# A change to a kernel

A Trainium2 kernel in raw Bass. Each change is traced through the code before it is run; then its result is given, and at the end why.

## The inputs

From the reference program:

~~~python
kernel_name = 'mk_gnn_ffn_d2_gnn_r32_6ed72a'
~~~

The reference program's inputs, by name, type and shape:

~~~text
x: float32 [3125, 256]
src: int32 [50000]
dst: int32 [50000]
edge_attr_3: float32 [50000, 3]
edge_type_64: int32 [50000]
L0_gnn_query_emb: float32 [256]
L0_gnn_Wq: float32 [256, 256]
L0_gnn_bq: float32 [256]
L0_gnn_Wk: float32 [256, 256]
L0_gnn_bk: float32 [256]
L0_gnn_Wv: float32 [256, 256]
L0_gnn_bv: float32 [256]
L0_gnn_rel_w: float32 [64, 64]
L0_gnn_Wo: float32 [256, 256]
L0_gnn_bo: float32 [256]
L0_gnn_gamma: float32 [256]
L0_gnn_beta: float32 [256]
L0_ffn_attention_mask: float32 [8, 1, 1, 128]
L0_ffn_wr: float32 [256, 1]
L0_ffn_br: float32 [1]
L0_ffn_w1: float32 [256, 1024]
L0_ffn_b1: float32 [1024]
L0_ffn_w2: float32 [1024, 256]
L0_ffn_b2: float32 [256]
L1_gnn_lin_src_w0: float32 [64, 64]
L1_gnn_lin_src_w1: float32 [64, 64]
L1_gnn_lin_dst_w0: float32 [64, 64]
L1_gnn_lin_dst_w1: float32 [64, 64]
L1_gnn_tp1_w00: float32 [64, 64]
L1_gnn_tp1_w11: float32 [64, 64]
L1_gnn_tp1_w01: float32 [64, 64]
L1_gnn_tp1_w10: float32 [64, 64]
L1_gnn_tp2_w00: float32 [64, 64]
L1_gnn_tp2_w11: float32 [64, 64]
L1_gnn_tp2_w01: float32 [64, 64]
L1_gnn_tp2_w10: float32 [64, 64]
L1_gnn_lin_hidden_w0: float32 [64, 64]
L1_gnn_lin_hidden_w1: float32 [64, 64]
L1_gnn_lin_scalar_w: float32 [64, 64]
L1_ffn_Wr: float32 [256, 8]
L1_ffn_W1s: float32 [256, 1024]
L1_ffn_b1s: float32 [1024]
L1_ffn_W2s: float32 [1024, 256]
L1_ffn_b2s: float32 [256]
L1_ffn_W1p: float32 [8, 256, 1024]
L1_ffn_b1p: float32 [8, 1024]
L1_ffn_W2p: float32 [8, 1024, 256]
L1_ffn_b2p: float32 [8, 256]
~~~

## The kernel

This version passes the check below. Parts that the changes do not touch are left out, as marked.

~~~python
from contextlib import ExitStack
import numpy as np
import concourse.bass as bass
from concourse import mybir
ALU = mybir.AluOpType
ACT = mybir.ActivationFunctionType
F32 = mybir.dt.float32
BF16 = mybir.dt.bfloat16
I32 = mybir.dt.int32
U32 = mybir.dt.uint32
AX = mybir.AxisListType
ENGINE = mybir.EngineType
# ... lines 13 to 15 left out
D = 256
P = 125
# ... lines 18 to 20 left out
H, HD = 4, 64
NREL = 64
EP = 128
U = 4
T = -(-((E + NT * (EP - 1)) // EP) // (2 * U)) * 2 * U
STEPS = T // U
# ... lines 27 to 32 left out
NF = FF // 128
NE = 8
# ... lines 35 to 41 left out
CT = 128 // H
CS = CT // U
NC = T // CT
LAG = CS + 2
LANE_STEPS = 3
PLACES = 6
SPLIT = (0, 320, G * P)
PARTS = (slice(0, 112), slice(112, P))
# ... lines 50 to 61 left out
        self.eng, self.sem, self.n = eng, sem, 0
# ... lines 63 to 69 left out
def build_constants(nc, m):
    with ExitStack() as ctx:
        sem = Sems(nc, ctx)
# ... lines 73 to 78 left out
        def _(pool):
# ... lines 80 to 83 left out
            ch(pool.memset(m.ident[:, :], 0.0))
            ch(pool.affine_select(out=m.ident[:, :], in_=m.ident[:, :], compare_op=ALU.not_equal, fill=1.0,
# ... lines 86 to 91 left out
        def _(dve):
# ... lines 93 to 95 left out
            ch(dve.tensor_copy(m.part[:, :], part_i[:, :]))
@stage
def build_sort(nc, m, a, x_room, rows, vec, half):
# ... lines 99 to 105 left out
    RR, RP, RK = 4, 4, 3
    STATS, NORM, QKV = 0, 14, 20
    with ExitStack() as ctx:
        sem = Sems(nc, ctx)
        def sb(name, shape, dt=F32):
            return ctx.enter_context(nc.sbuf_tensor(f"o_{name}", shape, dt))
        def ps(name, parts=128):
            return ctx.enter_context(nc.psum_tensor(f"o_{name}", [parts, 512], F32))
# ... lines 114 to 140 left out
        earlier = [sb(f"earlier{b}", [EP, U]) for b in range(2)]
# ... lines 142 to 146 left out
        place = [sb(f"place{r}", [EP, U], U32) for r in range(RP)]
# ... lines 148 to 156 left out
        rel = sb("rel", [NREL, HD])
# ... lines 158 to 160 left out
        ps_t, ps_vk, ps_q, ps_cnt = ps("ps_t"), ps("ps_vk"), ps("ps_q"), ps("ps_cnt")
# ... lines 162 to 177 left out
        s_sum = sem("o_sum")
# ... lines 179 to 198 left out
        s_rel = sem("o_rel")
# ... lines 200 to 269 left out
        def _(pool):
# ... lines 271 to 282 left out
            for s in range(ST):
                pool.wait_ge(s_place, s + 1)
                pool.sem_inc(s_go, 1)
                for u in range(U):
                    pool.indirect_dma_start(
                        out=m.rec_d[:, :], out_offset=bass.IndirectOffsetOnAxis(ap=place[s % RP][:, u:u + 1], axis=0),
# ... lines 289 to 292 left out
        def _(act):
            act.wait_ge(s_src, 32)
            act.activation(rec_in[:, :, R_SRC], src_i[:, :], ACT.Copy).then_inc(s_pack, 1)
            act.wait_ge(s_type, 32)
            act.activation(rec_in[:, :, R_TYPE], type_i[:, :], ACT.Copy).then_inc(s_pack, 1)
            act.wait_ge(s_turn, 2)
            act.activation(turned.rearrange("i b e -> i (b e)"), ps_t[0:BT, 0:NB * EP], ACT.Copy).then_inc(s_turned, 1)
            act.activation(turned_b.rearrange("i b e -> i (b e)"), ps_vk[0:BT, 0:NB * EP], ACT.Copy
                           ).then_inc(s_turned, 1)
            act.wait_ge(s_key, KEYS)
            act.activation(rec_in[:, 0:FULL, R_LO], lo[:, 0:FULL], ACT.Copy).then_inc(s_pack, 1)
            act.activation(rec_in[:, 0:FULL, R_DST], dst_f[:, 0:FULL], ACT.Copy).then_inc(s_pack, 1)
            act.wait_ge(s_vec, 32)
            act.activation(rec_in[:, :, R_VEC:R_VEC + 3], vec_in[:, :, :], ACT.Copy).then_inc(s_pack, 1)
            act.wait_ge(s_w, 16 * 8)
            act.activation(w_q[:, :, :], w_q[:, :, :], ACT.Copy, scale=0.125).then_inc(s_scaled, 1)
            act.activation(b_q[:, :], b_q[:, :], ACT.Copy, scale=0.125).then_inc(s_scaled, 1)
            act.activation(qe_all[:, :, :], qe[:, :, None].to_broadcast([128, 2, P]), ACT.Copy, scale=0.1
                           ).then_inc(s_scaled, 1)
            act.activation(rel[:, :], rel[:, :], ACT.Copy, scale=0.2).then_inc(s_rel, 1)
            for k in range(3):
                act.wait_ge(s_rel, k + 1)
                act.activation(m.rel_b[:, k, :], rel[:, :], ACT.Copy).then_inc(s_relb, 1)
            act.wait_ge(s_ln, 5)
            act.activation(rstd[:, :], rstd[:, :], ACT.Sqrt).then_inc(s_sq, 1)
            for s in range(QKV, ST):
                j = slot(s, QKV)
                if j is not None:
# ... lines 321 to 323 left out
                    act.activation(h_t[j % 2][:, :, :], ps_t[:, 0:256].rearrange("p (k n) -> p k n", k=2)[:, :, 0:P],
                                   ACT.Copy).then_inc(s_ht, 1)
                for k in range(3):
                    j = slot(s, QKV + 2 + k)
                    if j is not None:
# ... lines 329 to 332 left out
                        act.activation(m.q[:, j, k, :], qf[j % 2][:, :], ACT.Copy).then_inc(s_term, 1)
        @block.tensor
        def _(pe):
            def turn_rows(to, x):
                for b in range(NB):
                    last = pe.transpose(to[0:BT, b * EP:(b + 1) * EP], x[:, b * BT:(b + 1) * BT], m.ident[:, :])
                last.then_inc(s_turn, 1)
            def histogram(s):
# ... lines 341 to 343 left out
                for u in range(U):
                    t = U * s + u
                    last = pe.matmul(ps_q[0:NH, 0:P], hi_hot[:, t, :], lo_hot[s % 2][:, u, :], start=t == 0,
# ... lines 347 to 377 left out
            pe.transpose(ps_q[0:P, 128:128 + NH], hist_t[:, :], m.ident[0:NH, 0:NH]).then_inc(s_sum, 1)
            pe.wait_ge(s_pre, HIST)
            pe.matmul(ps_q[0:P, 192:192 + NH], m.ones[0:P, 0:P], hist[:, :], start=True, stop=True)
            pe.matmul(ps_q[0:P, 256:256 + NH], m.after[0:P, 0:P], hist[:, :], start=True, stop=True
                      ).then_inc(s_sum, 1)
            pe.wait_ge(s_turned, 2)
            for s in range(-1, ST):
# ... lines 385 to 387 left out
                if s == NORM:
# ... lines 389 to 392 left out
                    for k in range(2):
                        last = pe.matmul(ps_q[0:P, 0:D], qe_all[:, k, :], w_q[:, k, :], start=k == 0, stop=k == 1)
                    last.then_inc(s_bias_mm, 1)
                j = slot(s, QKV)
                if j is not None:
# ... lines 398 to 400 left out
                    for k in range(2):
                        last = pe.transpose(ps_t[:, k * 128:k * 128 + P], m.h[:, j, k * 128:(k + 1) * 128],
                                            m.ident[0:P, 0:P])
                    last.then_inc(s_tr, 1)
                j = slot(s, QKV + 1)
                if j is not None:
# ... lines 407 to 413 left out
                    for k in range(2):
                        last = pe.matmul(ps_q[0:P, 0:D], h_t[j % 2][:, k, :], w_q[:, k, :], start=k == 0, stop=k == 1)
                    last.then_inc(s_mm, 1)
        @block.vector
        def _(dve):
# ... lines 419 to 431 left out
            rim = slice(FULL, NE_T)
# ... lines 433 to 443 left out
            for s in range(ST):
                if s % PART == 0:
                    ts = slice(U * s, U * (s + PART))
# ... lines 447 to 454 left out
            ch(dve.tensor_copy(hist_t[:, :], ps_q[0:NH, 0:P]))
            dve.wait_ge(s_sum, 1)
            ch(dve.tensor_copy(hist[:, :], ps_q[0:P, 128:128 + NH]))
            dve.wait_ge(s_sum, 2)
            ch(dve.tensor_scalar(tiles_f[:, :], ps_q[0:P, 192:192 + NH], float(EP - 1), None, ALU.add))
# ... lines 460 to 465 left out
            ch(dve.scalar_tensor_tensor(start[:, :], tiles_f[:, :], float(EP), ps_q[0:P, 256:256 + NH],
                                        ALU.mult, ALU.add))
            assert ch.n == START
            def prepare(s):
# ... lines 470 to 472 left out
                dve.tensor_scalar(lo_hot_t[b].rearrange("p u q -> p (u q)"), row_lo[r][:, :], m.part[:, 0:1], None,
# ... lines 474 to 504 left out
            def settle(s):
# ... lines 506 to 510 left out
                dve.tensor_reduce(base[:, :], picked[:, :, :], AX.X, ALU.add).then_inc(s_pick, 1)
# ... lines 512 to 515 left out
                dve.tensor_tensor(place[s % RP][:, :], base[:, :], earlier[b][:, :], ALU.add).then_inc(s_place, 1)
            def number_tiles():
                ch = Chain(dve, s_nt)
                ch(dve.tensor_scalar(number[:, :], m.part[0:STEPS, 0:1].to_broadcast([STEPS, U]), float(U), None,
# ... lines 520 to 523 left out
                dve.tensor_reduce(of_tile[:, :], passed[:, :, :], AX.X, ALU.add).then_inc(s_tile, 1)
                dve.wait_ge(s_tile, 1)
                dve.tensor_scalar(of_tile_i[:, :], of_tile[:, :], float(NT - 1), None, ALU.min).then_inc(s_nt, 1)
            def split_relations():
                for k in range(2):
                    dve.wait_ge(s_relb, k + 1)
                    dve.tensor_tensor(rel[:, :], rel[:, :], m.rel_b[:, k, :], ALU.subtract).then_inc(s_rel, 1)
# ... lines 531 to 542 left out
            def beside(s):
# ... lines 544 to 564 left out
                if s == NORM + 1:
                    dve.wait_ge(s_bias_mm, 1)
                    dve.tensor_tensor(b_vk[:, :], b_vk[:, :], ps_vk[0:P, :], ALU.add).then_inc(s_bias, 1)
                    dve.tensor_tensor(b_q[:, :], b_q[:, :], ps_q[0:P, 0:D], ALU.add).then_inc(s_bias, 1)
                j = slot(s, QKV + 2)
                if j is not None:
# ... lines 571 to 578 left out
                    dve.tensor_tensor(qf[j % 2][:, :], ps_q[0:P, 0:D], b_q[:, :], ALU.add).then_inc(s_take, 1)
# ... lines 580 to 598 left out
def build_reload(nc, m, a):
# ... lines 600 to 607 left out
    with ExitStack() as ctx:
        sem = Sems(nc, ctx)
        def sb(name, shape, dt=F32):
            return ctx.enter_context(nc.sbuf_tensor(f"r_{name}", shape, dt))
# ... lines 612 to 620 left out
        ps = [ctx.enter_context(nc.psum_tensor(f"r_ps{i}", [64, 8, 64], F32)) for i in range(3)]
        ps_k = ctx.enter_context(nc.psum_tensor("r_psk", [128, 2 * D], F32))
# ... lines 623 to 652 left out
        def _(pe):
            i64 = m.ident[0:64, 0:64]
# ... lines 655 to 679 left out
            for half in range(2):
                to, rows = ps_k[:, half * D:(half + 1) * D], half * 128
# ... lines 682 to 687 left out
        def _(dve):
# ... lines 689 to 691 left out
            ch(dve.tensor_copy(pick[:, 64 + PADS:64 + PADS + 190:3], m.ident[0:64, 0:64]))
            ch(dve.tensor_copy(pick_x[:, 0:64], m.ident[0:64, 0:64]))
# ... lines 694 to 711 left out
            dve.tensor_copy(kron[:, :], ps_k[:, :]).then_inc(s_ev, 1)
# ... lines 713 to 722 left out
def build_links(nc, m):
    W = NC * 128
    with ExitStack() as ctx:
        sem = Sems(nc, ctx)
        def sb(name, shape, dt=F32):
            return ctx.enter_context(nc.sbuf_tensor(f"k_{name}", shape, dt))
# ... lines 729 to 731 left out
        last = sb("last", [EP, H])
# ... lines 733 to 737 left out
        ps_r = ctx.enter_context(nc.psum_tensor("k_psr", [STEPS, 2 * U * EP], F32))
# ... lines 739 to 747 left out
        def _(dve):
# ... lines 749 to 751 left out
            ch(dve.tensor_reduce(m.hsel[:, :], m.ident.rearrange("p (t h) -> p h t", h=H), AX.X, ALU.add))
            ch(dve.tensor_reduce(m.tsel[:, :], m.ident.rearrange("p (t h) -> p t h", h=H), AX.X, ALU.add))
            ch(dve.tensor_copy(last[:, :], m.ident[:, 127:128].to_broadcast([EP, H])))
            marks["sel"] = ch.n
            dve.wait_ge(s_pe, 2)
            ch(dve.tensor_copy(dt.rearrange("p c e -> p (c e)"), ps_d[:, 0:W]))
# ... lines 758 to 761 left out
            ch(dve.tensor_tensor(m.cut[:, 1:W], row[:, 1:W], row[:, 0:W - 1], ALU.not_equal))
            ch(dve.memset(m.cut[:, 0:W + 1:128], 0.0))
# ... lines 764 to 780 left out
        def _(pe):
            for k, field in enumerate((R_LO, R_TYPE)):
                for u in range(U):
                    last_ = pe.transpose(ps_r[:, (k * U + u) * EP:(k * U + u + 1) * EP], m.rec[:, u:T:U, field],
                                         m.ident[:, :])
            last_.then_inc(s_pe, 1)
            pe.wait_ge(s_ch, marks["dst4"])
            for c in range(NC):
                last_ = pe.transpose(ps_d[:, c * 128:(c + 1) * 128],
                                     dst4[:, c * CT:(c + 1) * CT, :].rearrange("p t h -> p (t h)"), m.ident[:, :])
# ... lines 791 to 797 left out
            pe.transpose(ps_e[:, AT_HS:AT_HS + 128], m.hsel[:, :], m.ident[:, :]).then_inc(s_pe, 1)
        @block.scalar
        def _(act):
            act.wait_ge(s_pe, 1)
            act.activation(turned[:, :], ps_r[:, :], ACT.Copy).then_inc(s_act, 1)
            act.wait_ge(s_ch, marks["cut"])
            act.activation(m.cut[:, :], m.cut[:, :], ACT.Copy, scale=-BIG).then_inc(s_act, 1)
# ... lines 805 to 810 left out
def build_attention(nc, m, room):
    W = U * EP
    HW = HD + 1
    R = 3
    with ExitStack() as ctx:
        sem = Sems(nc, ctx)
        used = [0]
        def sb(name, shape, dt=F32):
            return ctx.enter_context(nc.sbuf_tensor(f"a_{name}", shape, dt))
        def part(n):
            used[0] += n
            return room[:, used[0] - n:used[0]]
        strip = sb("strip", [EP, LANE_STEPS * U, PLACES + 1, D])
        rowb = [sb(f"row{r}", [128, 2 * W], BF16) for r in range(R)]
        ht = [sb(f"ht{b}", [128, 2 * W], BF16) for b in range(2)]
        kmod = part(U * D).rearrange("p (u d) -> p u d", u=U)
        hot = [part(U * P).rearrange("p (u n) -> p u n", u=U) for _ in range(2)]
        msg = [part(U * H * HW).rearrange("p (u h d) -> p u h d", u=U, h=H) for _ in range(2)]
        both = part(256)
        bwd, fwd = both[:, 0:128], both[:, 128:256]
        turned, top = part(128), part(128)
        ends = part(2 * H).rearrange("p (c h) -> p c h", c=2)
        mine = part(2 * CT).rearrange("p (c t) -> p c t", c=2)
        cc = part(2)
        fac = part(H)[0:P, :]
        sc = [part(CT * H).rearrange("p (t h) -> p t h", h=H) for _ in range(3)]
        reach = part(CT + 1)[0:H, :]
        over = part(P)[0:H, :]
        back = part(CT + 1)[0:H, :]
        carry = part(2 * CT)[0:H, :].rearrange("h (c t) -> h c t", c=2)
        drop = part(1)[0:H, :]
# ... lines 842 to 847 stand in the diff
        ps_i, ps_f, ps_m = ps_c[:, 192:192 + 2 * CT], ps_c[0:P, 256:256 + H], ps_c[:, 384:512]
        s_row = [sem(f"a_row{r}") for r in range(R)]
        s_kv = [sem(f"a_kv{r}") for r in range(R)]
        s_go = sem("a_go")
        s_ht = sem("a_ht")
# ... lines 853 to 858 stand in the diff
        s_wv = sem("a_wv")
        s_mm = sem("a_mm")
        s_add = sem("a_add")
        s_scaled = sem("a_scaled")
        s_link = sem("a_link")
        s_ch = sem("a_ch")
        s_w = sem("a_w")
        s_fac = sem("a_fac")
        s_kept = [sem(f"a_kept{b}") for b in range(2)]
        block = ctx.enter_context(nc.Block())
        LINKS, CHAIN = 5, 18
        KEEP = LAG + R
        (XS, FWD, BWD, ENDS, FIRST, REACH, BACK, LEFT, RIGHT, MINE, DROP, OVER, DIAG, CC, FWD_L, BWD_R, TOP, LESS
         ) = range(1, CHAIN + 1)
        def added(s, u):
            return 1 + s * U + u
        def lanes(s):
            return slice(s % LANE_STEPS * U, s % LANE_STEPS * U + U), s // LANE_STEPS % PLACES
        def node_tiles(s, engine):
            return node_tiles_of(nc, m, s, engine)
        @block.gpsimd
        def _(pool):
# ... lines 881 to 886 stand in the diff
                    pool.wait_ge(s_wv, behind + 1)
                    pool.sem_inc(s_go, 1)
                lane, place = lanes(s)
                for u in range(U):
                    t = s * U + u
                    pool.indirect_dma_start(
                        out=strip[:, lane.start + u, place:place + 2, :].rearrange("p a d -> p (a d)"), out_offset=None,
                        in_=m.kv_d[:, :], in_offset=bass.IndirectOffsetOnAxis(ap=m.src[:, t:t + 1], axis=0)
                        ).then_inc(s_kv[s % R], 16)
        @block.sync
        def _(sp):
            for s in range(STEPS + KEEP):
                if s < STEPS:
                    if s >= R:
                        sp.wait_ge(s_ht, s - R + 1)
                    sp.dma_start(rowb[s % R][:, :], m.rows_d[s:s + 1, :].to_broadcast([128, 2 * W])
                                 ).then_inc(s_row[s % R], 16)
                v = s - KEEP
                if v >= 0:
                    sp.wait_ge(s_hot, v + 1)
                    sp.dma_start(m.hot_d[v], hot[v % 2]).then_inc(s_kept[v % 2], 16)
            for b in range(2):
                sp.wait_ge(s_kept[b], 16 * len(range(b, STEPS, 2)))
        @block.scalar
        def _(act):
            def weighted(s):
                c, k, b = s // CS, s % CS, s % 2
                lane, place = lanes(s)
                w = sc[c % 3]
                if s >= 2:
                    act.wait_ge(s_mm, U * (s - 1))
                act.wait_ge(s_w, c + 1)
                for u in range(U):
                    for h in range(H):
# ... lines 921 to 928 stand in the diff
                if now >= LAG:
                    weighted(now - LAG)
                if now % CS == 1 and 0 <= c < NC:
                    act.wait_ge(s_ch, CHAIN * c + LESS)
                    act.activation(sc[c % 3][:, :, :], sc[c % 3][:, :, :], ACT.Exp).then_inc(s_w, 1)
        @block.tensor
        def _(pe):
            def queries(s):
                b = s % 2
                pe.wait_ge(s_ht, s + 1)
                tiles = node_tiles(s, ENGINE.PE)
                if s >= 2:
                    pe.wait_ge(s_prod, s - 1)
                for u, j in enumerate(tiles):
                    for k in range(3):
                        last = pe.matmul(ps_q[b][:, u, :], ht[b][0:P, u * EP:(u + 1) * EP], m.q[:, j, k, :],
# ... lines 945 to 957 stand in the diff
                    pe.wait_ge(s_hot, s + 1)
                    pe.wait_ge(s_wv, s + 1)
                for u in (2 * half, 2 * half + 1):
                    pe.wait_ge(s_add, added(s, u) - 1)
                    pe.matmul(ps_v[u % 2][:, 0:H * HW], hot[b][:, u, :],
                              msg[b][:, u, :, :].rearrange("p h d -> p (h d)"), start=True, stop=True
                              ).then_inc(s_mm, 1)
            def turn_scores(c):
                pe.wait_ge(s_sum, CS * (c + 1))
                pe.transpose(ps_x, sc[c % 3].rearrange("p t h -> p (t h)"), m.ident[:, :]).then_inc(s_link, 1)
            def gather_ends(c):
# ... lines 969 to 977 left out
            def spread_drop(c):
                pe.wait_ge(s_ch, CHAIN * c + DIAG)
                pe.matmul(ps_f, over[:, :], diag[:, :], start=True, stop=True).then_inc(s_link, 1)
            def turn_top(c):
                pe.wait_ge(s_ch, CHAIN * c + TOP)
                pe.wait_ge(s_fac, c + 1)
                pe.transpose(ps_m, top, m.ident[:, :]).then_inc(s_link, 1)
            queries(0)
            relations(0)
            for now in range(STEPS + LAG + 1):
                c, k, v = now // CS - 1, now % CS, now - LAG - 1
# ... lines 989 to 992 left out
                if now + 1 < STEPS:
                    queries(now + 1)
# ... lines 995 to 1002 left out
                if now + 1 < STEPS:
                    relations(now + 1)
                if v >= 0:
                    aggregate(v, 1)
        @block.vector
        def _(dve):
            def make(s):
                dve.wait_ge(s_row[s % R], 16 * (s // R) + 16)
                if s >= 2:
                    dve.wait_ge(s_rel, s - 1)
                dve.tensor_scalar(ht[s % 2][:, :], rowb[s % R][:, :], m.part[:, 0:1], None, ALU.is_equal
                                  ).then_inc(s_ht, 1)
            def modify(s):
                lane, place = lanes(s)
                dve.wait_ge(s_kv[s % R], 16 * U * (s // R) + 16 * U)
# ... lines 1018 to 1029 stand in the diff
                k = s % CS
                dve.tensor_reduce(sc[s // CS % 3][:, k * U:k * U + U, :].rearrange("p u h -> p (u h)"),
                                  kmod.rearrange("p u (h d) -> p (u h) d", h=H), AX.X, ALU.add).then_inc(s_sum, 1)
            def one_hot(s):
                if s >= 2:
                    dve.wait_ge(s_mm, U * (s - 1))
                    dve.wait_ge(s_kept[s % 2], 16 * (s // 2))
                dve.tensor_tensor(hot[s % 2][:, :, :], m.iota[:, None, 0:P].to_broadcast([EP, U, P]),
                                  m.rec[:, s * U:s * U + U, R_LO:R_LO + 1].to_broadcast([EP, U, P]), ALU.is_equal
                                  ).then_inc(s_hot, 1)
            def add(s, u, tiles):
                if s < 0:
                    return
                dve.wait_ge(s_mm, s * U + u + 1)
                dve.wait_ge(s_add, added(s, u))
                if u == 0 and s >= CS and s % CS == 0:
                    dve.wait_ge(s_scaled, s // CS)
                agg = m.agg[:, tiles[u], :, :].rearrange("p h d -> p (h d)")
# ... lines 1048 to 1086 left out
            def pick(c):
                dve.wait_ge(s_link, LINKS * c + 3)
                dve.tensor_tensor(mine[:, :, :], ps_i.rearrange("p (c t) -> p c t", c=2),
# ... lines 1090 to 1092 left out
                dve.tensor_scalar(over[:, :], m.iota[0:H, 0:P], m.cross[:, 0, c:c + 1], m.cross[:, 1, c:c + 1],
                                  ALU.is_equal, ALU.mult).then_inc(s_ch, 1)
                dve.wait_ge(*chain(c, DROP))
                dve.tensor_scalar(diag[:, :], m.ident[0:H, 0:H], drop[:, 0:1], None, ALU.mult).then_inc(s_ch, 1)
                dve.wait_ge(*chain(c, MINE))
                dve.tensor_reduce(cc, mine[:, :, :], AX.X, ALU.add).then_inc(s_ch, 1)
# ... lines 1099 to 1114 left out
            for now in range(STEPS + LAG + 2):
                c, k, v = now // CS - 1, now % CS, now - LAG - 1
                linked = 0 <= c < NC
                if now + 2 < STEPS:
                    make(now + 2)
# ... lines 1120 to 1124 left out
                if now < STEPS:
                    modify(now)
                add(v - 1, 3, tiles)
                if 0 <= now - LAG < STEPS:
                    one_hot(now - LAG)
# ... lines 1130 to 1133 left out
                if now < STEPS:
                    multiply(now)
# ... lines 1136 to 1139 left out
                if now < STEPS:
                    total(now)
# ... lines 1142 to 1148 left out
def build_geometric(nc, m):
    MW = D
    R = 6
# ... lines 1152 to 1155 left out
    with ExitStack() as ctx:
        sem = Sems(nc, ctx)
        def sb(name, shape, dt=F32):
            return ctx.enter_context(nc.sbuf_tensor(name, shape, dt))
        rows = [sb(f"g_rows{r}", [EP, U, 64 + 512]) for r in range(R)]
# ... lines 1161 to 1173 left out
        ps_t = ctx.enter_context(nc.psum_tensor("g_pst", [128, U, EP], F32))
# ... lines 1175 to 1177 left out
        s_x = [sem(f"g_x_{r}") for r in range(R)]
# ... lines 1179 to 1196 left out
        s_prod = sem("g_prod")
        s_sum = sem("g_sum")
        block = ctx.enter_context(nc.Block())
        @block.gpsimd
        def _(pool):
            def gather(s, r):
                if s >= R:
                    pool.wait_ge(s_vec, s - R + 1)
# ... lines 1205 to 1209 left out
            for s in range(STEPS):
                gather(s, s % R)
        @block.sync
        def _(sp):
            for s in range(STEPS):
                if s >= RH:
                    sp.wait_ge(s_prod, 2 * (s - RH) + 2)
                sp.dma_start(hot[s % RH][:, :, :], m.hot_d[s]).then_inc(s_hot[s % RH], 16)
        @block.scalar
        def _(act):
            def turned(s, b):
                act.wait_ge(s_tr, s + 1)
                act.activation(ut[b][:, :, :], ps_t[:, :, :], ACT.Copy).then_inc(s_ut, 1)
# ... lines 1223 to 1225 left out
            def exps(s, b):
# ... lines 1227 to 1235 left out
                for u in range(U):
                    last = act.activation(t1[:, u, :], rows[s % R][:, u, 512:576], ACT.Copy,
                                          scale=m.unit2[:, s * U + u:s * U + u + 1])
                last.then_inc(s_ex, 1)
            def scaled(s, b):
                act.wait_ge(s_vec, s + 1)
                if s >= RM:
                    act.wait_ge(s_prod, 2 * (s - RM) + 2)
                for u in range(U):
                    act.activation(msg[s % RM][:, u, 64:256], vec[b][:, u, :], ACT.Copy, scale=en[s % 3][:, u:u + 1])
# ... lines 1246 to 1248 left out
                for u in range(U):
                    last = act.activation(h[:, u, :], h[:, u, :], ACT.Copy, scale=rz[b][:, u:u + 1])
# ... lines 1251 to 1264 left out
        def _(pe):
            def turn(s, r):
                pe.wait_ge(s_y, s + 1)
                for u in range(U):
                    last = pe.transpose(ps_t[:, u, :], rows[r][:, u, 0:128], m.ident[:, :])
# ... lines 1270 to 1287 left out
            def aggregate(s, k):
# ... lines 1289 to 1291 left out
                pe.wait_ge(s_sum, s * U + 2 * k + 2)
                for u in (2 * k, 2 * k + 1):
                    last = pe.matmul(ps_a[k][:, u % 2, :], hot[s % RH][:, u, :], msg[s % RM][:, u, :], start=True, stop=True)
                last.then_inc(s_prod, 1)
# ... lines 1296 to 1298 left out
            for s in range(STEPS + BEHIND):
                b = s % 2
                if s + 1 < STEPS:
                    turn(s + 1, (s + 1) % R)
# ... lines 1303 to 1311 left out
        def _(dve):
            def projected(s, r):
                dve.wait_ge(s_x[r], 16 * U * (s // R) + 16 * U)
# ... lines 1315 to 1318 left out
            def lead(s, r):
                dve.wait_ge(s_xr, s + 1)
                dve.tensor_reduce(rows[r][:, :, 0:64], xr[:, :, :, :], AX.X, ALU.add).then_inc(s_y, 1)
            def largest(s, b):
                dve.wait_ge(s_out, s + 1)
                dve.wait_ge(s_nm, s)
                dve.tensor_reduce(mx[:, :], ps_o[b][:, :, 128:192], AX.X, ALU.max).then_inc(s_mx, 1)
# ... lines 1326 to 1328 left out
            def addition(s, u, j):
                if u % 2 == 0:
                    dve.wait_ge(s_prod, 2 * s + u // 2 + 1)
                dve.wait_ge(s_sum, s * U + u + U)
                dve.tensor_tensor(m.agg[:, j, :], m.agg[:, j, :], ps_a[u // 2][:, u % 2, :], ALU.add
                                  ).then_inc(s_sum, 1)
            def step(s, r):
# ... lines 1336 to 1344 left out
                if s + AHEAD < STEPS:
                    projected(s + AHEAD, (r + AHEAD) % R)
                add(0)
                if s + AHEAD < STEPS:
                    lead(s + AHEAD, (r + AHEAD) % R)
# ... lines 1350 to 1368 left out
                if not last:
                    dve.tensor_tensor(t1[:, :, :], t1[:, :, :], ps_o[b][:, :, 0:64], ALU.add).then_inc(s_t1, 1)
                    if s >= RM:
                        dve.wait_ge(s_prod, 2 * (s - RM) + 2)
                    dve.wait_ge(s_t1, s + 1)
                    dve.tensor_tensor(msg[s % RM][:, :, 0:64], t1[:, :, :], ex[b][:, :, :], ALU.mult).then_inc(s_msg, 1)
            dve.memset(m.agg[:, :, :], 0.0).then_inc(s_sum, U)
# ... lines 1376 to 1378 left out
            for s in range(STEPS + BEHIND):
                step(s, s % R)
@stage
def build_dense(nc, m, a, rows, vec, half):
# ... lines 1383 to 1387 left out
    with ExitStack() as ctx:
        sem = Sems(nc, ctx)
        def sb(name, shape, dt=F32):
            return ctx.enter_context(nc.sbuf_tensor(f"d_{name}", shape, dt))
        bank = [ctx.enter_context(nc.psum_tensor(f"d_ps{b}", [128, 512], F32)) for b in range(8)]
# ... lines 1393 to 1419 left out
        part = sb("part", [P, NT, 4])
# ... lines 1421 to 1457 left out
        s_sum = sem("d_sum")
# ... lines 1459 to 1492 left out
        def group(g):
            return slice(g * G, (g + 1) * G)
        def tiles(g, i):
            return range(g * G + 2 * i, g * G + min(2 * i + 2, G))
        def span(g, i):
            return slice(tiles(g, i)[0], tiles(g, i)[-1] + 1)
        def local(g, i):
            return slice(2 * i, min(2 * i + 2, G))
        @block.sync
        def _(sp):
# ... lines 1503 to 1514 left out
            with nc.allow_non_contiguous_dma(reason="a few hundred words, once"):
# ... lines 1516 to 1523 left out
            with nc.allow_non_contiguous_dma(reason="a few hundred words, once"):
# ... lines 1525 to 1530 left out
            for g in range(NG):
                sp.wait_ge(s_n3, g + 1)
                for p in PARTS:
                    gs = slice(g * G, (g + 1) * G)
# ... lines 1535 to 1546 left out
        def _(pe):
            def turn_sums(g, i):
# ... lines 1549 to 1552 left out
                for n, j in enumerate(tiles(g, i)):
                    for k in range(2):
                        to = (2 * n + k) * 128
                        last = pe.transpose(ps_t[q % 2][:, to:to + P], slot[g % 2][:, j - g * G, k * 128:(k + 1) * 128],
                                            m.ident[0:P, 0:P])
# ... lines 1558 to 1568 left out
            def turn(g, i):
# ... lines 1570 to 1573 left out
                for n, j in enumerate(tiles(g, i)):
                    for k in range(2):
                        at = (2 * n + k) * 128
                        last = pe.transpose(ps_w[q % 2][:, at:at + P], m.h[:, j, k * 128:(k + 1) * 128],
                                            m.ident[0:P, 0:P])
# ... lines 1579 to 1643 left out
            def turn_back(g, i):
# ... lines 1645 to 1648 left out
                for n, j in enumerate(tiles(g, i)):
                    for k in range(2):
                        at = (2 * n + k) * 128
                        last = pe.transpose(bank[q % 2][:, at:at + P], m.h[:, j, k * 128:(k + 1) * 128], m.ident[0:P, 0:P])
# ... lines 1653 to 1675 left out
        def _(act):
# ... lines 1677 to 1684 left out
            def turned_sums(g, i):
# ... lines 1686 to 1689 left out
                act.activation(rt[q % RT][:, 0:n, :, :],
                               ps_t[q % 2][:, 0:n * 256].rearrange("p (n k c) -> p n k c", k=2, c=128)[:, :, :, 0:P],
                               ACT.Copy).then_inc(s_ht0, 1)
# ... lines 1693 to 1704 left out
            def turned(g, i):
# ... lines 1706 to 1708 left out
                act.activation(h_t[:, :, js[0] * P:(js[-1] + 1) * P].rearrange("p k (j c) -> p j k c", c=P),
                               view[:, :, :, 0:P], ACT.Copy).then_inc(s_ht, 1)
# ... lines 1711 to 1737 left out
            act.activation(wr_all[:, :, :], wr[:, :, None].to_broadcast([128, 2, P]), ACT.Copy).then_inc(s_all, 1)
# ... lines 1739 to 1767 left out
            def turned_back(g, i):
# ... lines 1769 to 1772 left out
                act.activation(rt[q % RT][:, 0:n, :, :],
                               bank[q % 2][:, 0:n * 256].rearrange("p (n k c) -> p n k c", k=2, c=128)[:, :, :, 0:P],
                               ACT.Copy).then_inc(s_ht3, 1)
# ... lines 1776 to 1789 left out
        def _(dve):
            ch = Chain(dve, s_div)
            ch(dve.tensor_scalar(dz[:, :, :], m.agg[:, :, :, HD], 0.0, None, ALU.is_equal))
            ch(dve.tensor_tensor(rd[:, :, :], m.agg[:, :, :, HD], dz[:, :, :], ALU.add))
# ... lines 1794 to 1797 left out
            def prepare(g):
# ... lines 1799 to 1801 left out
                dve.tensor_tensor(hd(v[g % 2]), hd(v[g % 2]), dz[:, group(g), :, None].to_broadcast([P, G, H, HD]),
                                  ALU.mult).then_inc(s_vz, 1)
                dve.tensor_tensor(hd(slot[g % 2][:, :, :]), m.agg[:, group(g), :, 0:HD],
                                  rd[:, group(g), :, None].to_broadcast([P, G, H, HD]), ALU.mult).then_inc(s_mult, 1)
# ... lines 1806 to 1854 left out
            def unit_norms():
# ... lines 1856 to 1858 left out
                ch(dve.tensor_reduce(vn[:, :], vsq, AX.X, ALU.add))
            def unit_vectors():
# ... lines 1861 to 1868 left out
                ch(dve.tensor_reduce(m.unit2[:, :], vsq, AX.X, ALU.add))
# ... lines 1870 to 1884 left out
            def normalise(g):
# ... lines 1886 to 1895 left out
                dve.tensor_tensor(m.x[:, js, :], m.x[:, js, :], m.h[:, js, :], ALU.add).then_inc(s_sum, 1)
            def own_weights(g):
                js = slice(g * G, (g + 1) * G)
# ... lines 1899 to 1901 left out
                dve.tensor_tensor(own[:, :, :], row[:, g * G * P:(g + 1) * G * P].rearrange("p (u n) -> p u n", u=G),
                                  m.ident[0:P, None, 0:P].to_broadcast([P, G, P]), ALU.mult).then_inc(s_own, 1)
                dve.wait_ge(s_own, g + 1)
                dve.tensor_reduce(w[:, js], own[:, :, :], AX.X, ALU.add).then_inc(s_w, 1)
            def order(j):
                lo, hi = j * P, (j + 1) * P
                mine = w[:, j:j + 1]
                dve.wait_ge(s_part, j)
                if j:
                    dve.tensor_scalar(junk[:, 0, 0:lo], row[:, 0:lo], mine, None, ALU.is_ge, ALU.add,
                                      accum_out=part[:, j, 0:1])
                if j < NT - 1:
                    dve.tensor_scalar(junk[:, 1, hi:N], row[:, hi:N], mine, None, ALU.is_gt, ALU.add,
                                      accum_out=part[:, j, 1:2])
                dve.tensor_scalar(junk[:, 2, lo:hi], row[:, lo:hi], mine, None, ALU.is_gt, ALU.add,
                                  accum_out=part[:, j, 2:3])
                dve.scalar_tensor_tensor(junk[:, 3, 0:P], row[:, lo:hi], mine, m.before[0:P, 0:P],
                                         ALU.is_equal, ALU.mult, accum_out=part[:, j, 3:4]).then_inc(s_part, 1)
            def gates():
                ch = Chain(dve, s_gate)
                dve.wait_ge(s_part, NT)
                ch(dve.tensor_reduce(rank[:, :], part[:, :, :], AX.X, ALU.add))
# ... lines 1924 to 1932 left out
            def gated(g):
                js = slice(g * G, (g + 1) * G)
# ... lines 1935 to 1970 left out
            dve.memset(part[:, :, :], 0.0).then_inc(s_zero, 1)
# ... lines 1972 to 1998 left out
            dve.wait_ge(s_sum, NG)
# ... lines 2000 to 2021 left out
def build_tail(nc, m, a, out, rows):
# ... lines 2023 to 2026 left out
    with ExitStack() as ctx:
        sem = Sems(nc, ctx)
        def sb(name, shape, dt=F32):
            return ctx.enter_context(nc.sbuf_tensor(f"e_{name}", shape, dt))
        def ps(name, banks):
            return ctx.enter_context(nc.psum_tensor(f"e_{name}", [128, 512 * banks], F32))
# ... lines 2033 to 2044 left out
        ht = [w2s.rearrange("p c d -> p (c d)")[:, b * NF * EP:(b + 1) * NF * EP].rearrange("p (c e) -> p c e", c=NF)
# ... lines 2046 to 2049 left out
        def part(parts, *shape):
            size = 1
            for n in shape:
                size *= n
            used[0] += size
            flat = room[0:parts, used[0] - size:used[0]]
            return flat.rearrange("p (j e) -> p j e", e=shape[1]) if len(shape) == 2 else flat
# ... lines 2057 to 2067 left out
        mask, p, cmp_, rank, sel, tot, upto, place = [part(P, NT, NE) for _ in range(8)]
# ... lines 2069 to 2112 left out
        s_sum = sem("e_sum")
# ... lines 2114 to 2128 left out
        def _(dve):
# ... lines 2130 to 2257 left out
            for t in range(ET):
# ... lines 2259 to 2265 left out
                dve.tensor_tensor(y[b], ps_y[b][:, 0:D], b2[:, e, :], ALU.add).then_inc(s_sum, 1)
                dve.wait_ge(s_sum, t + 1)
# ... lines 2268 to 2358 left out
        def _(pe):
# ... lines 2360 to 2446 left out
            def layer2(t):
# ... lines 2448 to 2450 left out
                if t >= 2:
                    pe.wait_ge(s_sum, t - 1)
# ... lines 2453 to 2469 left out
        def _(act):
# ... lines 2471 to 2474 left out
            def turned(g, i):
# ... lines 2476 to 2478 left out
                act.activation(h_t[:, :, js[0] * P:(js[-1] + 1) * P].rearrange("p k (j c) -> p j k c", c=P),
                               view[:, :, :, 0:P], ACT.Copy).then_inc(s_ht, 1)
# ... lines 2481 to 2504 left out
            def turned_rows(t):
# ... lines 2506 to 2508 left out
                act.activation(xt[t % 2], ps_t[:, 0:2 * EP].rearrange("p (k e) -> p k e", k=2), ACT.Copy).then_inc(s_xt, 1)
# ... lines 2510 to 2529 left out
def move(nc, tag, loads):
    with ExitStack() as ctx:
        sem = Sems(nc, ctx)
        s = [sem(f"mv_{tag}{i}") for i in range(2)]
        block = ctx.enter_context(nc.Block())
        def issue(eng, mine, s_mine):
            for dst, src in mine:
                eng.dma_start(dst, src).then_inc(s_mine, 16)
            if mine:
                eng.wait_ge(s_mine, 16 * len(mine))
# ... lines 2540 to 2545 left out
def build_l0(nc, m, a, x_room, rows, vec, half):
    with ExitStack() as l1:
        def sb(name, shape, dt=F32):
            return l1.enter_context(nc.sbuf_tensor(name, shape, dt))
# ... lines 2550 to 2555 left out
        m.rel_b = sb("rel_b", [NREL, 3, HD], BF16)
# ... lines 2557 to 2563 left out
def build(nc, a, out):
    m = Memory()
    with ExitStack() as top:
        def sb(name, shape, dt=F32, to=top):
            return to.enter_context(nc.sbuf_tensor(name, shape, dt))
# ... lines 2569 to 2582 left out
        m.ident = sb("ident", [128, 128])
        m.ones = sb("ones", [128, 128])
        m.before = sb("before", [128, 128])
        m.after = sb("after", [128, 128])
        m.iota = sb("iota", [128, 128])
        m.part = sb("part", [128, 1])
# ... lines 2589 to 2636 left out
~~~

## The check

Each version is built for the chip and then run in the instruction-level simulator with its race detector on. The run must end, and the outputs must be finite and agree with the reference within bounds. A version can fail by a data race, a semaphore race, a deadlock, NaN or inf, wrong values, a read of memory that it has not written, or a refusal by the build. The simulator fills memory that was never written with NaN and refuses most reads of bytes that still belong to an earlier tile.

## Change 1, to the kernel above

~~~diff
--- before.py
+++ after.py
@@ -842,6 +842,8 @@
         diag = part(H)[0:H, :]
         ps_q = [ctx.enter_context(nc.psum_tensor(f"a_psq{b}", [EP, U, D], F32)) for b in range(2)]
         ps_r = ctx.enter_context(nc.psum_tensor("a_psr", [EP, 2 * U, HD], F32))
+        ps_k = ps_r[:, U:2 * U, :]
+        LIFTED = U - 1
         ps_v = [ctx.enter_context(nc.psum_tensor(f"a_psv{b}", [P, 512], F32)) for b in range(2)]
         ps_c = ctx.enter_context(nc.psum_tensor("a_psc", [128, 512], F32))
         ps_x, ps_e = ps_c[:, 0:128], ps_c[0:H, 128:128 + 2 * CT]
@@ -853,6 +855,7 @@
         s_q = sem("a_q")
         s_rel = sem("a_rel")
         s_kmod = sem("a_kmod")
+        s_lift = sem("a_lift")
         s_prod = sem("a_prod")
         s_sum = sem("a_sum")
         s_hot = sem("a_hot")
@@ -881,6 +884,7 @@
             for s in range(STEPS):
                 if s >= LANE_STEPS:
                     pool.wait_ge(s_kmod, s - LANE_STEPS + 1)
+                    pool.wait_ge(s_rel, s - LANE_STEPS + 1)
                     pool.sem_inc(s_go, 1)
                 behind = s - LANE_STEPS * (PLACES - 1)
                 if behind >= 0:
@@ -921,8 +925,15 @@
                         act.activation(msg[b][:, u, h, 0:HD], strip[:, lane.start + u, place, h * HD:(h + 1) * HD],
                                        ACT.Copy, scale=w[:, k * U + u, h:h + 1])
                 act.activation(msg[b][:, :, :, HD], w[:, k * U:k * U + U, :], ACT.Copy).then_inc(s_wv, 1)
+            def lift(s):
+                act.wait_ge(s_rel, s + 1)
+                if s:
+                    act.wait_ge(s_sum, s)
+                act.activation(kmod[:, LIFTED, :].rearrange("p (h d) -> p h d", h=H), ps_k, ACT.Copy).then_inc(s_lift, 1)
             for now in range(STEPS + LAG):
                 c = now // CS - 1
+                if now < STEPS:
+                    lift(now)
                 if now % CS == 1 and 0 <= c < NC:
                     act.wait_ge(s_link, LINKS * c + 4)
                     act.activation(fac[:, :], ps_f[:, :], ACT.Exp).then_inc(s_fac, 1)
@@ -945,13 +956,21 @@
                                          start=k == 0, stop=k == 2)
                 last.then_inc(s_q, 1)
             def relations(s):
+                lane, place = lanes(s)
                 if s >= 1:
                     pe.wait_ge(s_kmod, s)
-                for u in range(U):
+                    pe.wait_ge(s_lift, s)
+                for u in range(LIFTED):
                     for k in range(3):
-                        last = pe.matmul(ps_r[:, u, :], ht[s % 2][0:NREL, W + u * EP:W + (u + 1) * EP],
-                                         m.rel_b[:, k, :], start=k == 0, stop=k == 2)
-                last.then_inc(s_rel, 1)
+                        pe.matmul(ps_r[:, u, :], ht[s % 2][0:NREL, W + u * EP:W + (u + 1) * EP],
+                                  m.rel_b[:, k, :], start=k == 0, stop=k == 2)
+                for k in range(3):
+                    pe.matmul(ps_k, ht[s % 2][0:NREL, W + LIFTED * EP:W + U * EP],
+                              m.rel_b[:, k, None, :].to_broadcast([NREL, H, HD]), start=k == 0, stop=False)
+                pe.wait_ge(s_kv[s % R], 16 * U * (s // R) + 16 * U)
+                pe.matmul(ps_k, m.ident[:, :],
+                          strip[:, lane.start + LIFTED, place + 1, :].rearrange("p (h d) -> p h d", h=H),
+                          start=False, stop=True).then_inc(s_rel, 1)
             def aggregate(s, half):
                 b = s % 2
                 if half == 0:
@@ -1018,12 +1037,15 @@
                 dve.wait_ge(s_rel, s + 1)
                 if s:
                     dve.wait_ge(s_sum, s)
-                dve.tensor_tensor(kmod.rearrange("p u (h d) -> p u h d", h=H),
-                                  strip[:, lane, place + 1, :].rearrange("p u (h d) -> p u h d", h=H),
-                                  ps_r[:, 0:U, None, :].to_broadcast([EP, U, H, HD]), ALU.add).then_inc(s_kmod, 1)
+                few = slice(lane.start, lane.start + LIFTED)
+                dve.tensor_tensor(kmod[:, 0:LIFTED, :].rearrange("p u (h d) -> p u h d", h=H),
+                                  strip[:, few, place + 1, :].rearrange("p u (h d) -> p u h d", h=H),
+                                  ps_r[:, 0:LIFTED, None, :].to_broadcast([EP, LIFTED, H, HD]), ALU.add
+                                  ).then_inc(s_kmod, 1)
             def multiply(s):
                 dve.wait_ge(s_q, s + 1)
                 dve.wait_ge(s_kmod, s + 1)
+                dve.wait_ge(s_lift, s + 1)
                 dve.tensor_tensor(kmod[:, :, :], kmod[:, :, :], ps_q[s % 2][:, :, :], ALU.mult).then_inc(s_prod, 1)
             def total(s):
                 dve.wait_ge(s_prod, s + 1)
~~~

### Trace

1. The hunks in order.
 - PSUM names: `ps_k = ps_r[:, U:2 * U, :]` and `LIFTED = 3`.
 - New semaphore `s_lift`.
 - Pool: added wait on `s_rel` before a gather reuses a lane of `strip`.
 - ACT: new `lift(s)`, which copies `ps_k` to `kmod[:, 3, :]` at the head of each trip.
 - PE `relations`: new waits on `s_lift` and `s_kv`; lane 3 is summed into `ps_k` by three bf16 matmuls and one identity matmul on `strip`.
 - DVE `modify`: covers lanes 0 to 2 only. `multiply` also waits on `s_lift`.

2. Shape and bank. `ps_r` is [128, 8, 64] fp32, 2048 bytes per partition, so exactly one bank. Lanes 0 to 2 use columns 0:192 and `ps_k` uses 256:512. Column block 192:256 is no longer written, and `ps_r[:, 0:LIFTED, None, :]` no longer reads it. The `ps_k` output is N=256, within one matmul's limit. Growth in SBUF is nil.

3. Do the flags spoil a sum? The Trainium skill's PSUM page says that a `first_mm` matmul clears the written bits of its whole bank, not the data. Groups u=0, 1, 2 each run k=0..2 to the end before the next start. Then `ps_k` opens with `start=k == 0`, continues with `stop=False`, and closes with the identity matmul at `start=False`. No other start falls between, so the fourth matmul adds. The finished lanes keep their data.

4. Values. The moving operand `m.rel_b[:, k, None, :].to_broadcast([NREL, H, HD])` repeats the 64 relation columns for four heads, matching the old broadcast of `ps_r` over H. The stationary slice `W + 3*128 : W + 4*128` is lane 3's one-hot. Identity fp32 against `strip[:, lane.start + 3, place + 1, :]` gives the key row on its own partition. Each matmul pairs equal dtypes: bf16 with bf16, then F32 with F32. Could 0 times NaN spread? Every one of the 128 partitions is filled by the gather, and the same rows already feed sums and aggregation, so no never-written row enters.

5. Strip reuse. Gather s=3 has lanes 0:4 and place 1, and writes places 1:3, so it overwrites the keys of step 0 at place 1. PE now reads lane 3 of those keys. The pool waits for `s_kmod >= 1` and the new `s_rel >= 1`; the latter is raised by the last identity matmul of step 0. For s=18, place returns to 0 and writes 0:2; step 15 has place 5 and keys at 6, and step 3's values at place 1 are covered by `s_wv >= 4`. The reuse is closed by `pool.wait_ge(s_rel, s - LANE_STEPS + 1)`.

6. Could PE's `s_kv` wait be met by a later gather? `s_kv[0]` must reach 64 for step 0 and 128 for step 3. Gather 3 starts only after `s_rel >= 1`, which follows PE's wait, and after `s_kmod >= 1`, which follows DVE's. Each value has one meaning for both waiters.

7. `kmod` and `ps_k` reuse. `lift(s)` writes `kmod[:, 3]` after `s_sum >= s`, so `total(s-1)` has read it. `modify(s)` writes `kmod[:, 0:3]`, disjoint. `multiply(s)` waits for both producers. PE's `relations(s)` waits for `s_kmod >= s` and `s_lift >= s`, so neither reader is still in the bank when PE writes it. `make(s+2)` rewrites `ht[s%2]` after `s_rel >= s+1`, which comes from the last matmul of `relations(s)`; matmuls finish in program order by the skill.

8. ACT beside DVE in the bank. After `s_rel >= s+1`, `lift(s)` reads columns 256:512 while `modify(s)` may read 0:192. Nothing orders those two reads. The Trainium skill's PSUM page warns that ScalarE-read with VectorE-read on one bank and quadrant collides on silicon. As a memory race there is no write, and the bytes are disjoint; the check counts bank conflicts as races, so whether two reads count remains open. This is a real exposure.

9. Order of trips. Start: PE's `relations(0)` waits for gather 0, which waits for nothing; `lift(0)` then runs, and `relations(1)` waits for `s_lift >= 1`. Middle trip, now=20: CS=8, LAG=10. `lift(20)` needs `relations(20)`, issued in PE trip 19, which needs `lift(19)`, DVE `modify(19)` and gather 20. Gather 20 needs `s_wv >= 6`, that is `weighted(5)` of ACT trip 15. ACT's `weighted(10)` in trip 20 needs `s_mm >= 36`, so aggregate 8, of PE trip 19. All point backwards. Last: `lift(STEPS-1)` is matched by `relations(STEPS-1)`; no PE trip waits for a lift beyond it.

10. Does the link chain close a cycle with `lift`? In trip now with now % 8 == 1, ACT runs `lift(now)`, then waits for link 4. PE's `turn_top` waits for `s_fac >= c + 1`. If that call stands in PE trip now, `relations(now)` was issued a trip earlier and `lift(now)` is free. If it stood a trip earlier, before `relations(now)`, the two would block each other. The calls stand in left-out lines, so the trip is not printed. No cycle follows from the printed ones.

11. Weighing. Slots, counts, flags and values close. The riskiest new access is PE's read of `strip`, closed by the pool's added `s_rel` wait. Two exposures stay: the unordered ACT and DVE reads of one bank, and the place of `turn_top` relative to `lift`. Neither gives a certain failure from the printed lines, so a pass is the forecast, with a bank conflict next and a deadlock after it.

Verdict before the run: it passes the check (chance of passing: 62 in 100).

### Result

The version failed with a data race.

~~~text
PsumBankConflict: PSUM bank conflict (core 0): DVE READ(a_psr) and the earlier Activation READ(a_psr) both use PSUM bank 4, partitions 0-31, and nothing orders them: the earlier instruction is Activation instruction #120 and engine DVE is only synchronized with Activation instructions through #119.
Prior Instruction I-9945 : ACT Activation wait:S[a_rel]>=1 out=[dt.float32@x_set+768:[[6400, 128], [1, 256]]] in=[dt.float32@a_psr_set+256:[[512, 128], [1, 256]], 0, 1, 0] func=ActivationFunctionType.Copy  update:S[a_lift]++1
Current Instruction I-25034 : DVE TensorTensor wait:S[a_rel]>=1 out=[dt.float32@x_set:[[6400, 128], [1, 768]]] in=[dt.float32@a_strip_set+256:[[21504, 128], [1792, 3], [1, 256]], dt.float32@a_psr_set:[[512, 128], [64, 3], [0, 4], [1, 64]]] op=AluOpType.add  update:S[a_kmod]++1
~~~

## Trying a fix

Step 8 found it: I-9945 is `lift(0)` reading columns 256:512 of `a_psr`, and I-25034 is `modify(0)` reading 0:192. Both wait only for `a_rel` at 1. The order has to come before `modify` reads; `multiply` waits for `s_lift` too late.

~~~diff
--- before.py
+++ after.py
@@ -1038,4 +1038,5 @@
                 if s:
                     dve.wait_ge(s_sum, s)
+                dve.wait_ge(s_lift, s + 1)
                 few = slice(lane.start, lane.start + LIFTED)
                 dve.tensor_tensor(kmod[:, 0:LIFTED, :].rearrange("p u (h d) -> p u h d", h=H),
~~~

With `s_lift >= s + 1`, `modify(s)` follows `lift(s)`, and PE already waits for both before rewriting the bank. `lift(s)` needs `s_rel` and the previous `s_sum`, never `modify(s)`, so no printed cycle closes. The next increment of `s_lift` follows `total(s)`. The left-out link calls still matter: `LESS` must precede the next trip's `modify`, and `turn_top` must not precede the needed `relations`. Deadlock is therefore the chief remaining risk. Chance of passing: 80 in 100.

The patched version passed the check.

The run bears out the missing order: the check passes with DVE waiting for `s_lift` before it reads. The patched version was not run on a chip. `modify(0)` waits not only for `a_rel`, as the try says, but also for `s_kv[0]` at 64; that wait does not order it after `lift(0)` either. The patch cures the fault: `modify(s)` and the DVE work behind it now wait for `lift(s)`, and the change's other lines stand. The wait left in `multiply` is now redundant. The forecast's doubts about `LESS` and `turn_top` rested on left-out lines, and no deadlock appeared.

## Why change 1 failed

The Trainium skill's PSUM page gives the rule: two engines may not use one bank and quadrant at once, reads against reads included and disjoint columns too. Before the change DVE was the printed reader of `ps_r`, and `s_rel` and `s_kmod` ordered it against PE. The same page says that overlapping ScalarE and VectorE reads raise `PSUM_COLLISION` and mostly return wrong data on trn2, so a chip is exposed too.

The trace in hindsight. Step 8 had the exact pair and bank, and rightly took from the page that the two reads collide on silicon. It left open whether "two reads count" in the check; the result shows that a bank conflict between two reads is reported as a data race. Step 11 then found no "certain failure", although no printed wait orders the two reads at any step: the `s_sum` waits that both take from `s = 1` on do not order them against each other. Step 11 also called PE's read of `strip` the riskiest new access; the one that failed was ACT's read of `ps_k`.

Step 7's "neither reader is still in the bank when PE writes it" is right, but it covers PE against the readers and not the readers against each other. The cycle that step 10 left open did not occur: the patched version leaves the places of `lift` and `turn_top` as they were, and its run ended.

To carry over. When a change gives a second engine a read or a write in a PSUM bank and 32-partition quadrant that another engine already uses, find the wait, or the chain of waits, that orders the two accesses themselves. Waiting on the same producer semaphore does not order them, and disjoint columns do not help.
